# A change to a kernel

A Trainium2 kernel in Tile for eight cores. Each change is traced through the code before it is run; then its result is given, and at the end why.

## The inputs

From the reference program:

~~~python
kernel_name = 'mk_prb_d1_jaxref_r4_01d94d'
~~~

The reference program's inputs, by name, type and shape, before any split over the cores:

~~~text
L0_attn_x: bfloat16 [2, 2048, 256]
L0_attn_Wq: bfloat16 [256, 256]
L0_attn_bq: bfloat16 [256]
L0_attn_Wk: bfloat16 [256, 256]
L0_attn_bk: bfloat16 [256]
L0_attn_Wv: bfloat16 [256, 256]
L0_attn_bv: bfloat16 [256]
L0_attn_Wu: bfloat16 [256, 256]
L0_attn_bu: bfloat16 [256]
L0_attn_Wo: bfloat16 [256, 256]
L0_attn_bo: bfloat16 [256]
L0_attn_scale: bfloat16 [256]
L0_ffn_Wg: bfloat16 [8, 256]
L0_ffn_ln_scale: bfloat16 [8, 256]
L0_ffn_ln_bias: bfloat16 [8, 256]
L0_ffn_W1: bfloat16 [8, 256, 64]
L0_ffn_b1: bfloat16 [8, 64]
L0_ffn_W2: bfloat16 [8, 64, 256]
L0_ffn_b2: bfloat16 [8, 256]
~~~

## The kernel

This version passes the check below. Lines that stand in the diff are not repeated here, as marked.

~~~python
import concourse.bass as bass
from concourse import mybir
from concourse.masks import make_identity
from concourse.replica_groups import get_cc_xor_peer_info
BF = mybir.dt.bfloat16
F32 = mybir.dt.float32
ENG = mybir.EngineType
ACT = mybir.ActivationFunctionType
OP = mybir.AluOpType
AX = mybir.AxisListType
PSUM = bass.MemoryType.PSUM
BIG = -1.0e30
def input_shard_spec():
    return {"L0_attn_x": ("core_a", ("core_b", "hbm"), None)}
def kernel(tc, ins, outs):
    nc = tc.nc
    out = outs[0]
    I = {k.replace("L0_", ""): v for k, v in ins.items()}
    with (
        tc.sbuf_pool(name="sb", bufs=1) as sb,
        tc.tile_pool(name="tp", bufs=2, space=PSUM) as tp,
        tc.tile_pool(name="mm", bufs=4, space=PSUM) as mmp,
        tc.tile_pool(name="oo", bufs=1, space=PSUM) as oop,
    ):
# ... lines 25 to 30 stand in the diff
        nc.scalar.dma_start(out=xs[:, 2:4], in_=xv[:, 2:4])
        w = {}
# ... lines 33 to 334 stand in the diff
~~~

## The check

Each version is built for the chip and then run in the instruction-level simulator with its race detector on. The run must end, and the outputs must be finite and agree with the reference within bounds. A version can fail by a data race, a semaphore race, a deadlock, NaN or inf, wrong values, a read of memory that it has not written, or a refusal by the build. The simulator fills memory that was never written with NaN and refuses most reads of bytes that still belong to an earlier tile. Tile gives a tile its slot at its first write; tiles of one tag take their slots in the order in which the code first writes them, while other ready work may be reordered; a deadlock over slots is found when the kernel is built.

## Change 1, to the kernel above

~~~diff
--- before.py
+++ after.py
@@ -25,6 +25,7 @@
         T = lambda name, shape, dt=BF: sb.tile(shape, dt, name=name)
         mm = lambda shape, dt=F32: mmp.tile(shape, dt, name="mm")
         tpt = lambda shape, dt=BF: tp.tile(shape, dt, name="tp")
+        blk = lambda i: slice(i * 128, (i + 1) * 128)
         xs = T("xs", [128, 4, 256])
         xv = I["attn_x"].rearrange("b (t p) d -> p (b t) d", p=128)
         nc.sync.dma_start(out=xs[:, 0:2], in_=xv[:, 0:2])
@@ -33,302 +34,375 @@
         for n, eng in (("Wk", nc.sync), ("Wv", nc.scalar), ("Wq", nc.sync), ("Wu", nc.sync), ("Wo", nc.sync)):
             w[n] = T("w_" + n, [128, 2, 256])
             eng.dma_start(out=w[n][:], in_=I["attn_" + n].rearrange("(a p) e -> p a e", p=128))
-        sm = T("sm", [32, 256])
-        ident = T("ident", [128, 128])
-        make_identity(nc, ident[:])
-        for row, n in ((24, "attn_bq"), (25, "attn_bk"), (26, "attn_bu"), (27, "attn_scale")):
-            nc.gpsimd.dma_start(out=sm[row : row + 1, :], in_=I[n][None, :])
-        nc.gpsimd.dma_start(out=sm[0:8, :], in_=I["ffn_Wg"][:, :])
-        nc.gpsimd.dma_start(out=sm[8:16, :], in_=I["ffn_ln_scale"][:, :])
-        nc.gpsimd.dma_start(out=sm[16:24, :], in_=I["ffn_ln_bias"][:, :])
-        nc.gpsimd.dma_start(out=sm[28:32, 0:128], in_=I["ffn_b1"].rearrange("(m e) h -> m (e h)", m=4))
         w1 = T("w1", [128, 2, 8, 64])
         for h in range(2):
-            nc.sync.dma_start(
-                out=w1[:, h], in_=I["ffn_W1"][:, h * 128 : (h + 1) * 128, :].rearrange("e p c -> p e c")
-            )
+            nc.sync.dma_start(out=w1[:, h], in_=I["ffn_W1"][:, blk(h), :].rearrange("e p c -> p e c"))
         w2 = T("w2", [128, 4, 256])
         nc.sync.dma_start(out=w2[:], in_=I["ffn_W2"].rearrange("e h d -> (e h) d").rearrange("(m p) d -> p m d", p=128))
-        bv = T("bv", [1, 256])
-        nc.gpsimd.dma_start(out=bv[:], in_=I["attn_bv"][None, :])
-        b2 = T("b2", [9, 256])
-        nc.gpsimd.dma_start(out=b2[0:8, :], in_=I["ffn_b2"][:, :])
-        nc.gpsimd.dma_start(out=b2[8:9, :], in_=I["attn_bo"][None, :])
-        ones = T("ones", [128, 128])
-        nc.vector.memset(ones[:], 1.0)
-        eps = T("eps", [128, 1], F32)
-        nc.vector.memset(eps[:], 1e-5)
-        half = T("half", [128, 4], F32)
-        nc.vector.memset(half[:], 0.5)
-        cmask = T("cmask", [128, 128])
-        nc.gpsimd.affine_select(
-            out=cmask[:], in_=ones[:], pattern=[[1, 128]], compare_op=OP.is_ge, fill=0.0, base=0, channel_multiplier=-1
-        )
-        bmask = T("bmask", [128, 128])
-        nc.gpsimd.affine_select(
-            out=bmask[:].rearrange("p (a b) -> p a b", b=32),
-            in_=ones[:].rearrange("p (a b) -> p a b", b=32),
-            pattern=[[-32, 4], [0, 32]], compare_op=OP.is_ge, fill=0.0, base=0, channel_multiplier=1,
-        )
-        nc.gpsimd.affine_select(
-            out=bmask[:].rearrange("p (a b) -> p a b", b=32),
-            in_=bmask[:].rearrange("p (a b) -> p a b", b=32),
-            pattern=[[32, 4], [0, 32]], compare_op=OP.is_ge, fill=0.0, base=31, channel_multiplier=-1,
-        )
-        mneg = T("mneg", [8, 8, 64])
-        nc.gpsimd.memset(mneg[:], 0.0)
-        nc.gpsimd.affine_select(
-            out=mneg[:], in_=mneg[:], pattern=[[1, 8], [0, 64]], compare_op=OP.is_equal, fill=BIG, base=0,
-            channel_multiplier=-1,
-        )
-        tie = T("tie", [128, 4, 8], F32)
-        for e in range(8):
-            nc.gpsimd.memset(tie[:, :, e], float(8 - e))
-        ohT = T("ohT", [9, 512])
-        nc.gpsimd.memset(ohT[:], 1.0)
+        man = tc.manual_schedule(engines={ENG.PE, ENG.DVE, ENG.Activation, ENG.Pool})
+        col = tc.collective
         sin = T("sin", [128, 3, 256])
-        nc.gpsimd.memset(sin[:], 0.0)
         recv = T("recv", [128, 4, 7, 256])
-        with tc.collective(replica_groups=[list(range(8))], shared_outs=[sin[:], recv[:]], sems=5) as cc:
+        with man:
+            ones = T("ones", [128, 512])
+            nc.vector.memset(ones[:], 1.0)
+            eps = T("eps", [128, 1], F32)
+            nc.vector.memset(eps[:], 1e-5)
+            half = T("half", [128, 4], F32)
+            nc.vector.memset(half[:], 0.5)
+            ident = T("ident", [128, 128])
+            make_identity(nc, ident[:])
+            sma = T("sma", [4, 256])
+            for row, n in enumerate(("attn_bk", "attn_bq", "attn_bu", "attn_scale")):
+                nc.gpsimd.dma_start(out=sma[row : row + 1, :], in_=I[n][None, :])
+            bv = T("bv", [1, 256])
+            nc.gpsimd.dma_start(out=bv[:], in_=I["attn_bv"][None, :])
+            smb = T("smb", [28, 256])
+            nc.gpsimd.dma_start(out=smb[0:8, :], in_=I["ffn_Wg"][:, :])
+            nc.gpsimd.dma_start(out=smb[8:16, :], in_=I["ffn_ln_scale"][:, :])
+            nc.gpsimd.dma_start(out=smb[16:24, :], in_=I["ffn_ln_bias"][:, :])
+            nc.gpsimd.dma_start(out=smb[24:28, 0:128], in_=I["ffn_b1"].rearrange("(m e) h -> m (e h)", m=4))
+            b2 = T("b2", [9, 256])
+            nc.gpsimd.dma_start(out=b2[0:8, :], in_=I["ffn_b2"][:, :])
+            nc.gpsimd.dma_start(out=b2[8:9, :], in_=I["attn_bo"][None, :])
+            bmask = T("bmask", [128, 128])
+            b4 = lambda a: a.rearrange("p (a b) -> p a b", b=32)
+            nc.gpsimd.affine_select(
+                out=b4(bmask[:]), in_=b4(ones[:, 0:128]),
+                pattern=[[-32, 4], [0, 32]], compare_op=OP.is_ge, fill=0.0, base=0, channel_multiplier=1,
+            )
+            nc.gpsimd.affine_select(
+                out=b4(bmask[:]), in_=b4(bmask[:]),
+                pattern=[[32, 4], [0, 32]], compare_op=OP.is_ge, fill=0.0, base=31, channel_multiplier=-1,
+            )
+            cmask = T("cmask", [128, 128])
+            def causal(dst, src, n):
+                nc.gpsimd.affine_select(
+                    out=dst, in_=src, pattern=[[0, n], [1, 128]] if n > 1 else [[1, 128]],
+                    compare_op=OP.is_ge, fill=0.0, base=0, channel_multiplier=-1,
+                )
+            causal(cmask[:], ones[:, 0:128], 1)
+            p = tpt([128, 512], F32)
+            for _ in range(5):
+                nc.tensor.matmul(p[:], lhsT=ones[:, 0:128], rhs=ones[:], start=True, stop=True)
             st = T("st", [128, 4, 6], F32)
             mv = T("mv", [128, 4, 2], F32)
             rstd = T("rstd", [128, 4], F32)
-            rstd2 = T("rstd2", [128, 4], F32)
-            tmp4 = T("tmp4", [128, 4], F32)
-            for t in range(4):
+            xn = T("xn", [128, 4, 256])
+            xT = T("xT", [128, 2, 512])
+            xnT = T("xnT", [128, 2, 512])
+            xhT = T("xhT", [128, 2, 512])
+            wT = {n: T("wT_" + n, [128, 2, 256]) for n in ("Wk", "Wv", "Wq", "Wu", "Wo")}
+            def stats(t):
                 nc.vector.bn_stats(out=st[:, t], in_=xs[:, t])
                 nc.vector.bn_aggr(out=mv[:, t], in_=st[:, t])
-            nc.scalar.activation(rstd[:], mv[:, :, 1], ACT.Sqrt, bias=eps[:])
-            nc.vector.reciprocal(rstd[:], rstd[:])
-            xn = T("xn", [128, 4, 256])
-            for t in range(4):
-                nc.vector.tensor_scalar(xn[:, t], xs[:, t], mv[:, t, 0:1], rstd[:, t : t + 1], OP.subtract, OP.mult)
-            nc.gpsimd.tensor_tensor(tmp4[:], rstd[:], rstd[:], OP.mult)
-            nc.gpsimd.tensor_tensor(tmp4[:], tmp4[:], mv[:, :, 1], OP.mult)
-            nc.scalar.activation(rstd2[:], tmp4[:], ACT.Sqrt, bias=eps[:])
-            nc.vector.reciprocal(rstd2[:], rstd2[:])
-            nc.vector.tensor_tensor(rstd2[:], rstd2[:], rstd[:], OP.mult)
             def wtrans(n):
                 p = tpt([128, 2, 256])
                 for a in range(2):
                     for h in range(2):
-                        nc.tensor.transpose(p[:, h, a * 128 : (a + 1) * 128], w[n][:, a, h * 128 : (h + 1) * 128], ident[:])
+                        nc.tensor.transpose(p[:, h, blk(a)], w[n][:, a, blk(h)], ident[:])
                 return p
-            def xtrans(src, dst, copy):
-                p = tpt([128, 2, 512])
-                for t in range(4):
-                    for h in range(2):
-                        nc.tensor.transpose(p[:, h, t * 128 : (t + 1) * 128], src[:, t, h * 128 : (h + 1) * 128], ident[:])
-                copy(dst[:], p[:])
-            wT = {n: T("wT_" + n, [128, 2, 256]) for n in ("Wk", "Wv", "Wq", "Wu", "Wo")}
-            xT = T("xT", [128, 2, 512])
-            xnT = T("xnT", [128, 2, 512])
-            xhT = T("xhT", [128, 2, 512])
-            xtrans(xs, xT, nc.scalar.copy)
-            nc.scalar.copy(wT["Wk"][:], wtrans("Wk")[:])
-            xtrans(xn, xnT, nc.vector.tensor_copy)
-            nc.scalar.copy(wT["Wv"][:], wtrans("Wv")[:])
-            p = tpt([128, 2, 32])
+            def xtrans(src, pr):
+                p = tpt([128, 2, 256])
+                for i in range(2):
+                    for h in range(2):
+                        nc.tensor.transpose(p[:, h, blk(i)], src[:, 2 * pr + i, blk(h)], ident[:])
+                return p
+            half_cols = lambda pr: slice(pr * 256, pr * 256 + 256)
+            pair = lambda pr: slice(2 * pr, 2 * pr + 2)
+            for t in range(4):
+                stats(t)
+                if t % 2:
+                    pr = t // 2
+                    nc.scalar.activation(rstd[:, pair(pr)], mv[:, pair(pr), 1], ACT.Sqrt, bias=eps[:])
+                    p = xtrans(xs, pr)
+                    nc.scalar.copy(xT[:, :, half_cols(pr)], p[:])
+            for pr in range(2):
+                nc.vector.reciprocal(rstd[:, pair(pr)], rstd[:, pair(pr)])
+                for t in range(2 * pr, 2 * pr + 2):
+                    nc.vector.tensor_scalar(xn[:, t], xs[:, t], mv[:, t, 0:1], rstd[:, t : t + 1], OP.subtract, OP.mult)
+            rstd2 = T("rstd2", [128, 4], F32)
+            nmr2 = T("nmr2", [128, 4], F32)
+            nc.gpsimd.tensor_tensor(rstd2[:], rstd[:], rstd[:], OP.mult)
+            nc.gpsimd.tensor_tensor(rstd2[:], rstd2[:], mv[:, :, 1], OP.mult)
+            pk_ = wtrans("Wk")
+            nc.scalar.copy(wT["Wk"][:], pk_[:])
+            pv_ = wtrans("Wv")
+            nc.scalar.copy(wT["Wv"][:], pv_[:])
+            nc.scalar.activation(rstd2[:], rstd2[:], ACT.Sqrt, bias=eps[:])
+            for pr in range(2):
+                p = xtrans(xn, pr)
+                nc.vector.tensor_copy(xnT[:, :, half_cols(pr)], p[:])
+            smT = T("smT", [128, 2, 4], F32)
+            p = tpt([128, 2, 4])
             for h in range(2):
-                r = 32 if h == 0 else 28
-                nc.tensor.transpose(p[:, h, 0:r], sm[0:r, h * 128 : (h + 1) * 128], ident[0:r, 0:r])
-            smT = T("smT", [128, 2, 32], F32)
-            smB = T("smB", [128, 2, 32])
-            nc.vector.tensor_copy(smT[:, 0], p[:, 0])
-            nc.vector.tensor_copy(smT[:, 1, 0:28], p[:, 1, 0:28])
-            nc.vector.tensor_copy(smB[:, :, 0:24], p[:, :, 0:24])
-            bcol = lambda c, g: smT[:, g, c : c + 1]
+                nc.tensor.transpose(p[:, h], sma[:, blk(h)], ident[0:4, 0:4])
+            nc.vector.tensor_copy(smT[:], p[:])
+            bk_, bq_, bu_, sc_ = ([smT[:, g, c : c + 1] for g in range(2)] for c in range(4))
+            pq_ = wtrans("Wq")
+            nc.scalar.copy(wT["Wq"][:], pq_[:])
+            kT = T("kT", [128, 2, 512])
+            qT = T("qT", [128, 2, 512])
             def project(n, g):
                 p = mm([128, 512])
                 for h in range(2):
-                    nc.tensor.matmul(
-                        p[:], lhsT=wT[n][:, h, g * 128 : (g + 1) * 128], rhs=xnT[:, h], start=h == 0, stop=h == 1
-                    )
+                    nc.tensor.matmul(p[:], lhsT=wT[n][:, h, blk(g)], rhs=xnT[:, h], start=h == 0, stop=h == 1)
                 return p
-            kT = T("kT", [128, 2, 512])
-            qT = T("qT", [128, 2, 512])
-            def elu(n, col, dst, g):
+            def elu1(n, bias, g, eng):
                 p = project(n, g)
-                e = sb.tile([128, 512], F32, name="elu_e", bufs=2)
-                nc.scalar.activation(e[:], p[:], ACT.Exp, bias=bcol(col, g))
-                nc.vector.tensor_scalar(e[:], e[:], 1.0, 1.0, OP.min, OP.subtract)
-                nc.vector.scalar_tensor_tensor(dst[:, g], p[:], bcol(col, g), e[:], OP.add, OP.max)
-            for g in range(2):
-                elu("Wk", 25, kT, g)
-            nc.scalar.copy(wT["Wq"][:], wtrans("Wq")[:])
-            for g in range(2):
-                elu("Wq", 24, qT, g)
+                e = sb.tile([128, 512], F32, name=f"elu_{n}{g}")
+                nc.scalar.activation(e[:], p[:], ACT.Exp, bias=bias[g])
+                eng.tensor_scalar(e[:], e[:], 1.0, -1.0, OP.min, OP.add)
+                return p, e
+            def elu2(pe, bias, dst, g):
+                nc.vector.scalar_tensor_tensor(dst[:, g], pe[0][:], bias[g], pe[1][:], OP.add, OP.max)
             v = T("v", [128, 4, 256])
-            for tt in range(2):
+            th = T("th", [128, 4, 256])
+            kk = T("kk", [128, 4, 256])
+            def vproj(pr):
                 p = mm([128, 2, 256])
                 for i in range(2):
-                    t = 2 * tt + i
-                    for h in range(2):
-                        nc.tensor.matmul(
-                            p[:, i], lhsT=xnT[:, h, t * 128 : (t + 1) * 128], rhs=wT["Wv"][:, h], start=h == 0, stop=False
-                        )
-                    nc.tensor.matmul(p[:, i], lhsT=ones[0:1, :], rhs=bv[:], start=False, stop=True)
-                nc.scalar.activation(v[:, 2 * tt : 2 * tt + 2], p[:], ACT.Silu)
-            kk = T("kk", [128, 4, 256])
-            p = tpt([128, 4, 256])
-            for t in range(4):
-                for g in range(2):
-                    nc.tensor.transpose(p[:, t, g * 128 : (g + 1) * 128], kT[:, g, t * 128 : (t + 1) * 128], ident[:])
-            nc.vector.tensor_copy(kk[:], p[:])
+                    for h in range(2):
+                        nc.tensor.matmul(p[:, i], lhsT=xnT[:, h, blk(2 * pr + i)], rhs=wT["Wv"][:, h], start=h == 0, stop=False)
+                    nc.tensor.matmul(p[:, i], lhsT=ones[0:1, 0:128], rhs=bv[:], start=False, stop=True)
+                nc.scalar.activation(th[:, pair(pr)], p[:], ACT.Tanh, scale=0.5)
+                return p
+            def silu2(p, pr):
+                nc.vector.scalar_tensor_tensor(v[:, pair(pr)], th[:, pair(pr)], 1.0, p[:], OP.add, OP.mult)
+            def ktrans(pr):
+                p = tpt([128, 2, 256])
+                for i in range(2):
+                    for g in range(2):
+                        nc.tensor.transpose(p[:, i, blk(g)], kT[:, g, blk(2 * pr + i)], ident[:])
+                nc.scalar.copy(kk[:, pair(pr)], p[:])
+            for g in range(2):
+                elu2(elu1("Wk", bk_, g, nc.vector), bk_, kT, g)
+            pv = [vproj(pr) for pr in range(2)]
+            for pr in range(2):
+                silu2(pv[pr], pr)
+            pu_ = wtrans("Wu")
+            qe = [elu1("Wq", bq_, g, nc.gpsimd) for g in range(2)]
+            for pr in range(2):
+                ktrans(pr)
             S = T("S", [128, 256])
             L = T("L", [128, 4, 256])
-            pk = [mm([128, 2, 256]), mm([128, 2, 256])]
-            for n, po in ((4, pk[0][:, 0]), (3, pk[0][:, 1]), (2, pk[1][:, 0]), (1, pk[1][:, 1])):
+            def state(n, po):
                 for g in range(2):
-                    gs = slice(g * 128, (g + 1) * 128)
                     for t in range(n):
-                        nc.tensor.matmul(po[:, gs], lhsT=kk[:, t, gs], rhs=v[:, t, gs], start=t == 0, stop=t == n - 1)
-                dst = S[:] if n == 4 else L[:, n]
+                        nc.tensor.matmul(po[:, blk(g)], lhsT=kk[:, t, blk(g)], rhs=v[:, t, blk(g)], start=t == 0, stop=t == n - 1)
+            def mask_state(dst, po, n):
                 nc.vector.tensor_tensor(
-                    dst.rearrange("p (g c) -> p g c", g=2), po.rearrange("p (g c) -> p g c", g=2),
-                    bmask[:, None, :].to_broadcast([128, 2, 128]), OP.mult,
+                    dst.rearrange("p (n c) -> p n c", n=n), po.rearrange("p (n c) -> p n c", n=n),
+                    bmask[:, None, :].to_broadcast([128, n, 128]), OP.mult,
                 )
-            for arm in tc.SwitchCoreId([ENG.Pool], n=128):
-                r = arm.logical % 8
-                for s in range(r + 1, (r // 4) * 4 + 4):
-                    p = get_cc_xor_peer_info(arm.logical, r ^ s)
-                    cc.remote_dma(
-                        sin[:, r % 4, :], S[:], remote_sem=cc.sems[4],
-                        pid=p.peer_pid, routing_id=p.peer_routing_id, dma_engine_mask=p.peer_dma_mask,
-                    )
-                if r % 4:
-                    cc.wait_inc(cc.sems[4], 16 * (r % 4), acquire=[sin[:]])
-            nc.scalar.copy(wT["Wu"][:], wtrans("Wu")[:])
-            uT = T("uT", [128, 2, 512])
-            for g in range(2):
-                p = project("Wu", g)
-                nc.scalar.activation(uT[:, g], p[:], ACT.Silu, bias=bcol(26, g))
-            po = [oop.tile([128, 512], F32, name=f"o{g}") for g in range(2)]
-            em = T("em", [128, 2, 4, 4, 128])
-            for g in range(2):
-                ps = [mm([128, 4, 128]) for _ in range(4)]
-                for t in range(4):
-                    ts = slice(t * 128, (t + 1) * 128)
-                    for j in range(4):
-                        js = slice(32 * j, 32 * j + 32)
-                        nc.tensor.matmul(ps[j][:, t], lhsT=kT[js, g, ts], rhs=qT[js, g, ts], start=True, stop=True)
-                for j in range(4):
-                    nc.vector.tensor_tensor(
-                        em[:, g, j], ps[j][:], cmask[:, None, :].to_broadcast([128, 4, 128]), OP.mult
-                    )
-                for t in range(4):
-                    for j in range(4):
-                        nc.tensor.matmul(
-                            po[g][32 * j : 32 * j + 32, t * 128 : (t + 1) * 128],
-                            lhsT=v[:, t, g * 128 + 32 * j : g * 128 + 32 * j + 32], rhs=em[:, g, j, t],
-                            start=t == 0, stop=False,
-                        )
-                for t in range(1, 4):
-                    ts = slice(t * 128, (t + 1) * 128)
-                    nc.tensor.matmul(po[g][:, ts], lhsT=L[:, t, g * 128 : (g + 1) * 128], rhs=qT[:, g, ts], start=False, stop=False)
-            xh = T("xh", [128, 4, 256])
-            for t in range(4):
-                nc.vector.tensor_scalar(xh[:, t], xs[:, t], mv[:, t, 0:1], rstd2[:, t : t + 1], OP.subtract, OP.mult)
-            xtrans(xh, xhT, nc.scalar.copy)
-            p = mm([128, 5, 8])
-            for h in range(2):
-                nc.tensor.matmul(p[:, 4], lhsT=ones[:], rhs=smB[:, h, 0:8], start=h == 0, stop=h == 1)
-            sw = T("sw", [128, 8], F32)
-            nc.vector.tensor_scalar(sw[:], p[:, 4], -1.0, None, OP.mult)
-            lg = T("lg", [128, 4, 8], F32)
-            for t in range(4):
-                for h in range(2):
-                    nc.tensor.matmul(
-                        p[:, t], lhsT=xT[:, h, t * 128 : (t + 1) * 128], rhs=smB[:, h, 0:8], start=h == 0, stop=h == 1
-                    )
-            for t in range(4):
-                nc.vector.scalar_tensor_tensor(lg[:, t], sw[:], mv[:, t, 0:1], p[:, t], OP.mult, OP.add)
-            mx = T("mx", [128, 4], F32)
-            oh = T("oh", [128, 4, 8])
-            bc = lambda a: a[:, :, None].to_broadcast([128, 4, 8])
-            nc.vector.tensor_reduce(mx[:], lg[:], AX.X, OP.max)
-            nc.vector.tensor_tensor(lg[:], lg[:], bc(mx), OP.is_equal)
-            nc.vector.tensor_tensor(lg[:], lg[:], tie[:], OP.mult)
-            nc.vector.tensor_reduce(mx[:], lg[:], AX.X, OP.max)
-            nc.vector.tensor_tensor(oh[:], lg[:], bc(mx), OP.is_equal)
-            p = tpt([8, 512])
-            for t in range(4):
-                nc.tensor.transpose(p[:, t * 128 : (t + 1) * 128], oh[:, t], ident[:])
-            nc.vector.tensor_copy(ohT[0:8], p[:])
-            w1s = T("w1s", [128, 2, 8, 64])
-            for h in range(2):
-                nc.gpsimd.tensor_tensor(
-                    w1s[:, h], w1[:, h], smB[:, h, 8:16, None].to_broadcast([128, 8, 64]), OP.mult
-                )
-            pb = mm([128, 4])
-            for e in range(8):
-                for h in range(2):
-                    nc.tensor.matmul(
-                        pb[64 * (e % 2) : 64 * (e % 2) + 64, e // 2 : e // 2 + 1],
-                        lhsT=w1[:, h, e], rhs=smB[:, h, 16 + e : 17 + e], start=h == 0, stop=h == 1,
-                    )
-            b1e = T("b1e", [128, 4], F32)
-            nc.vector.tensor_tensor(b1e[:], pb[:], smT[:, 0, 28:32], OP.add)
-            hT = T("hT", [128, 4, 512])
-            for m in range(4):
-                p = mm([128, 512])
-                for h in range(2):
-                    nc.tensor.matmul(
-                        p[:], lhsT=w1s[:, h, 2 * m : 2 * m + 2], rhs=xhT[:, h], start=h == 0, stop=False
-                    )
-                nc.tensor.matmul(p[:], lhsT=mneg[:, 2 * m : 2 * m + 2], rhs=ohT[0:8], start=False, stop=True)
-                nc.scalar.activation(hT[:, m], p[:], ACT.Gelu, bias=b1e[:, m : m + 1])
-            rs = T("rs", [128, 4, 256], F32)
-            for t in range(4):
-                p = mm([128, 256])
-                for m in range(4):
-                    nc.tensor.matmul(p[:], lhsT=hT[:, m, t * 128 : (t + 1) * 128], rhs=w2[:, m], start=m == 0, stop=False)
-                nc.tensor.matmul(p[:], lhsT=ohT[:, t * 128 : (t + 1) * 128], rhs=b2[:], start=False, stop=True)
-                nc.vector.tensor_tensor(rs[:, t], p[:], xs[:, t], OP.add)
-            pw = wtrans("Wo")
-            for g in range(2):
-                nc.vector.tensor_scalar(wT["Wo"][:, g], pw[:, g], bcol(27, g), None, OP.mult)
-            sp = T("sp", [128, 256])
-            nc.vector.tensor_tensor(sp[:], sin[:, 0], sin[:, 1], OP.add)
-            nc.vector.tensor_tensor(sp[:], sp[:], sin[:, 2], OP.add)
-            sq = T("sq", [128, 2, 512])
-            uo = T("uo", [128, 2, 512])
-            for g in range(2):
-                nc.tensor.matmul(po[g][:], lhsT=sp[:, g * 128 : (g + 1) * 128], rhs=qT[:, g], start=False, stop=True)
-                nc.scalar.activation(sq[:, g], po[g][:], ACT.Square)
-                nc.vector.tensor_tensor(uo[:, g], po[g][:], uT[:, g], OP.mult)
-            pss = mm([128, 4])
-            for t in range(4):
+            with col(replica_groups=[list(range(8))], shared_outs=[sin[:], recv[:]], sems=5) as cc:
+                nc.gpsimd.memset(sin[:], 0.0)
+                pS = mm([128, 256])
+                state(4, pS[:])
+                mask_state(S[:], pS[:], 2)
                 for g in range(2):
-                    nc.tensor.matmul(
-                        pss[:, t : t + 1], lhsT=sq[:, g, t * 128 : (t + 1) * 128], rhs=ones[:, 0:1], start=g == 0, stop=g == 1
-                    )
-            rr = T("rr", [128, 4], F32)
-            nc.vector.tensor_scalar(rr[:], pss[:], 1.0 / 256.0, None, OP.mult)
-            nc.gpsimd.tensor_tensor(rr[:], rr[:], half[:], OP.pow)
-            nc.vector.tensor_scalar(rr[:], rr[:], 1e-8, None, OP.add)
-            nc.vector.reciprocal(rr[:], rr[:])
-            res = T("res", [128, 4, 256])
-            for t in range(4):
-                p = mm([128, 256])
-                for g in range(2):
-                    nc.tensor.matmul(
-                        p[:], lhsT=uo[:, g, t * 128 : (t + 1) * 128], rhs=wT["Wo"][:, g], start=g == 0, stop=g == 1
-                    )
-                nc.vector.scalar_tensor_tensor(res[:, t], p[:], rr[:, t : t + 1], rs[:, t], OP.mult, OP.add)
-            o = out.rearrange("b (c t p) d -> p t (b c) d", p=128, t=4)
-            for arm in tc.SwitchCoreId([ENG.Pool, ENG.SP], n=128):
-                r = arm.logical % 8
-                if r:
-                    p = get_cc_xor_peer_info(arm.logical, r)
-                    for t in range(4):
+                    elu2(qe[g], bq_, qT, g)
+                for arm in tc.SwitchCoreId([ENG.Pool], n=128):
+                    r = arm.logical % 8
+                    for s in range(r + 1, (r // 4) * 4 + 4):
+                        p = get_cc_xor_peer_info(arm.logical, r ^ s)
                         cc.remote_dma(
-                            recv[:, t, r - 1, :], res[:, t], remote_sem=cc.sems[t],
+                            sin[:, r % 4, :], S[:], remote_sem=cc.sems[4],
                             pid=p.peer_pid, routing_id=p.peer_routing_id, dma_engine_mask=p.peer_dma_mask,
                         )
-                else:
-                    for t in range(4):
-                        cc.wait_inc(cc.sems[t], 3 * 16 + 4 * 8, acquire=[recv[:, t]])
-                    for t in range(4):
-                        nc.sync.dma_start(out=o[:, t, 0, :], in_=res[:, t])
-                        nc.sync.dma_start(out=o[:, t, 1:8, :], in_=recv[:, t])
+                    if r % 4:
+                        cc.wait_inc(cc.sems[4], 16 * (r % 4), acquire=[sin[:]])
+                nc.scalar.copy(wT["Wu"][:], pu_[:])
+                pL = mm([128, 2, 256])
+                for n in (1, 2):
+                    state(n, pL[:, n - 1])
+                mask_state(L[:, 1:3].rearrange("p n c -> p (n c)"), pL[:].rearrange("p n c -> p (n c)"), 4)
+                em = T("em", [128, 2, 4, 4, 128])
+                po = [oop.tile([128, 2, 256], F32, name=f"o{pr}") for pr in range(2)]
+                def energies(pr):
+                    ps = [mm([128, 2, 2, 128]) for _ in range(4)]
+                    for i in range(2):
+                        for g in range(2):
+                            for j in range(4):
+                                js = slice(32 * j, 32 * j + 32)
+                                ts = blk(2 * pr + i)
+                                nc.tensor.matmul(ps[j][:, i, g], lhsT=kT[js, g, ts], rhs=qT[js, g, ts], start=True, stop=True)
+                    f = lambda j: ps[j][:].rearrange("p i g n -> p (i g) n")
+                    for j in (2, 3):
+                        nc.scalar.copy(em[:, pr, j], f(j))
+                        causal(em[:, pr, j], em[:, pr, j], 4)
+                    for j in (0, 1):
+                        nc.vector.tensor_tensor(
+                            em[:, pr, j], f(j), cmask[:, None, :].to_broadcast([128, 4, 128]), OP.mult
+                        )
+                def attend(pr):
+                    for i in range(2):
+                        for g in range(2):
+                            for j in range(4):
+                                nc.tensor.matmul(
+                                    po[pr][32 * j : 32 * j + 32, g, blk(i)],
+                                    lhsT=v[:, 2 * pr + i, g * 128 + 32 * j : g * 128 + 32 * j + 32],
+                                    rhs=em[:, pr, j, 2 * i + g], start=i == 0 and g == 0, stop=False,
+                                )
+                    for i in range(2):
+                        t = 2 * pr + i
+                        if t:
+                            for g in range(2):
+                                nc.tensor.matmul(
+                                    po[pr][:, g, blk(i)], lhsT=L[:, t, blk(g)], rhs=qT[:, g, blk(t)], start=False, stop=False
+                                )
+                energies(0)
+                pL3 = mm([128, 256])
+                state(3, pL3[:])
+                mask_state(L[:, 3], pL3[:], 2)
+                uT = T("uT", [128, 2, 512])
+                for g in range(2):
+                    p = project("Wu", g)
+                    nc.scalar.activation(uT[:, g], p[:], ACT.Silu, bias=bu_[g])
+                smbT = T("smbT", [128, 2, 24])
+                b1T = T("b1T", [128, 4], F32)
+                p = tpt([128, 2, 28])
+                for h in range(2):
+                    r = 28 if h == 0 else 24
+                    nc.tensor.transpose(p[:, h, 0:r], smb[0:r, blk(h)], ident[0:r, 0:r])
+                nc.vector.tensor_copy(smbT[:], p[:, :, 0:24])
+                nc.vector.tensor_copy(b1T[:], p[:, 0, 24:28])
+                attend(0)
+                pl = mm([128, 5, 8])
+                for h in range(2):
+                    nc.tensor.matmul(pl[:, 4], lhsT=ones[:, 0:128], rhs=smbT[:, h, 0:8], start=h == 0, stop=h == 1)
+                for t in range(4):
+                    for h in range(2):
+                        nc.tensor.matmul(pl[:, t], lhsT=xT[:, h, blk(t)], rhs=smbT[:, h, 0:8], start=h == 0, stop=h == 1)
+                energies(1)
+                sw = T("sw", [128, 8], F32)
+                nc.vector.tensor_scalar(sw[:], pl[:, 4], -1.0, None, OP.mult)
+                lg = T("lg", [128, 4, 8], F32)
+                for t in range(4):
+                    nc.vector.scalar_tensor_tensor(lg[:, t], sw[:], mv[:, t, 0:1], pl[:, t], OP.mult, OP.add)
+                mx = T("mx", [128, 4], F32)
+                oh = T("oh", [128, 4, 8])
+                bc = lambda a: a[:, :, None].to_broadcast([128, 4, 8])
+                tie = T("tie", [128, 4, 8], F32)
+                for e in range(8):
+                    nc.gpsimd.memset(tie[:, :, e], float(8 - e))
+                nc.vector.tensor_reduce(mx[:], lg[:], AX.X, OP.max)
+                nc.vector.tensor_tensor(lg[:], lg[:], bc(mx), OP.is_equal)
+                nc.vector.tensor_tensor(lg[:], lg[:], tie[:], OP.mult)
+                nc.vector.tensor_reduce(mx[:], lg[:], AX.X, OP.max)
+                nc.vector.tensor_tensor(oh[:], lg[:], bc(mx), OP.is_equal)
+                ohT = T("ohT", [9, 512])
+                nc.gpsimd.memset(ohT[:], 1.0)
+                mneg = T("mneg", [8, 8, 64])
+                nc.gpsimd.memset(mneg[:], 0.0)
+                nc.gpsimd.affine_select(
+                    out=mneg[:], in_=mneg[:], pattern=[[1, 8], [0, 64]], compare_op=OP.is_equal, fill=BIG, base=0,
+                    channel_multiplier=-1,
+                )
+                nc.vector.reciprocal(rstd2[:], rstd2[:])
+                nc.vector.tensor_tensor(rstd2[:], rstd2[:], rstd[:], OP.mult)
+                nc.vector.scalar_tensor_tensor(nmr2[:], mv[:, :, 0], -1.0, rstd2[:], OP.mult, OP.mult)
+                xh = T("xh", [128, 4, 256])
+                w1s = T("w1s", [128, 2, 8, 64])
+                for t in range(4):
+                    nc.gpsimd.tensor_scalar(xh[:, t], xs[:, t], rstd2[:, t : t + 1], nmr2[:, t : t + 1], OP.mult, OP.add)
+                for h in range(2):
+                    nc.gpsimd.tensor_tensor(w1s[:, h], w1[:, h], smbT[:, h, 8:16, None].to_broadcast([128, 8, 64]), OP.mult)
+                for pr in range(2):
+                    p = xtrans(xh, pr)
+                    nc.scalar.copy(xhT[:, :, half_cols(pr)], p[:])
+                attend(1)
+                p = tpt([8, 512])
+                for t in range(4):
+                    nc.tensor.transpose(p[:, blk(t)], oh[:, t], ident[:])
+                nc.vector.tensor_copy(ohT[0:8], p[:])
+                pb = mm([128, 4])
+                for e in range(8):
+                    for h in range(2):
+                        nc.tensor.matmul(
+                            pb[64 * (e % 2) : 64 * (e % 2) + 64, e // 2 : e // 2 + 1],
+                            lhsT=w1[:, h, e], rhs=smbT[:, h, 16 + e : 17 + e], start=h == 0, stop=h == 1,
+                        )
+                b1e = T("b1e", [128, 4], F32)
+                nc.vector.tensor_tensor(b1e[:], pb[:], b1T[:], OP.add)
+                pw = wtrans("Wo")
+                for g in range(2):
+                    nc.vector.tensor_scalar(wT["Wo"][:, g], pw[:, g], sc_[g], None, OP.mult)
+                sp = T("sp", [128, 256])
+                nc.vector.tensor_tensor(sp[:], sin[:, 0], sin[:, 1], OP.add)
+                nc.vector.tensor_tensor(sp[:], sp[:], sin[:, 2], OP.add)
+                hT = T("hT", [128, 4, 512])
+                for m in range(4):
+                    p = mm([128, 512])
+                    for h in range(2):
+                        nc.tensor.matmul(p[:], lhsT=w1s[:, h, 2 * m : 2 * m + 2], rhs=xhT[:, h], start=h == 0, stop=False)
+                    nc.tensor.matmul(p[:], lhsT=mneg[:, 2 * m : 2 * m + 2], rhs=ohT[0:8], start=False, stop=True)
+                    nc.scalar.activation(hT[:, m], p[:], ACT.Gelu, bias=b1e[:, m : m + 1])
+                sq = T("sq", [128, 2, 2, 256])
+                uo = T("uo", [128, 2, 2, 256])
+                rr = [T(f"rr{pr}", [128, 2], F32) for pr in range(2)]
+                rs = T("rs", [128, 4, 256], F32)
+                res = T("res", [128, 4, 256])
+                def earlier(pr):
+                    for g in range(2):
+                        nc.tensor.matmul(
+                            po[pr][:, g], lhsT=sp[:, blk(g)], rhs=qT[:, g, half_cols(pr)], start=False, stop=g == 1
+                        )
+                    nc.scalar.activation(sq[:, pr], po[pr][:], ACT.Square)
+                    nc.vector.tensor_tensor(uo[:, pr], po[pr][:], uT[:, :, half_cols(pr)], OP.mult)
+                def rms(pr):
+                    p = mm([128, 2])
+                    for i in range(2):
+                        for g in range(2):
+                            nc.tensor.matmul(p[:, i : i + 1], lhsT=sq[:, pr, g, blk(i)], rhs=ones[:, 0:1], start=g == 0, stop=g == 1)
+                    r = rr[pr]
+                    nc.vector.tensor_scalar(r[:], p[:], 1.0 / 256.0, None, OP.mult)
+                    nc.gpsimd.tensor_tensor(r[:], r[:], half[:, 0:2], OP.pow)
+                    nc.vector.tensor_scalar(r[:], r[:], 2e-8, None, OP.add)
+                    nc.vector.reciprocal(r[:], r[:])
+                def experts_out(pr):
+                    p = mm([128, 2, 256])
+                    for i in range(2):
+                        t = 2 * pr + i
+                        for m in range(4):
+                            nc.tensor.matmul(p[:, i], lhsT=hT[:, m, blk(t)], rhs=w2[:, m], start=m == 0, stop=False)
+                        nc.tensor.matmul(p[:, i], lhsT=ohT[:, blk(t)], rhs=b2[:], start=False, stop=False)
+                        nc.tensor.matmul(p[:, i], lhsT=ident[:], rhs=xs[:, t], start=False, stop=True)
+                    nc.scalar.copy(rs[:, pair(pr)], p[:])
+                def final(pr):
+                    p = mm([128, 2, 256])
+                    for i in range(2):
+                        t = 2 * pr + i
+                        for g in range(2):
+                            nc.tensor.matmul(p[:, i], lhsT=uo[:, pr, g, blk(i)], rhs=wT["Wo"][:, g], start=g == 0, stop=g == 1)
+                    for i in range(2):
+                        t = 2 * pr + i
+                        nc.vector.scalar_tensor_tensor(res[:, t], p[:, i], rr[pr][:, i : i + 1], rs[:, t], OP.mult, OP.add)
+                o = out.rearrange("b (c t p) d -> p t (b c) d", p=128, t=4)
+                def gather(pr):
+                    ts = range(2 * pr, 2 * pr + 2)
+                    for arm in tc.SwitchCoreId([ENG.Pool, ENG.SP], n=128):
+                        r = arm.logical % 8
+                        if r:
+                            p = get_cc_xor_peer_info(arm.logical, r)
+                            for t in ts:
+                                cc.remote_dma(
+                                    recv[:, t, r - 1, :], res[:, t], remote_sem=cc.sems[t],
+                                    pid=p.peer_pid, routing_id=p.peer_routing_id, dma_engine_mask=p.peer_dma_mask,
+                                )
+                        else:
+                            for t in ts:
+                                cc.wait_inc(cc.sems[t], 3 * 16 + 4 * 8, acquire=[recv[:, t]])
+                            for t in ts:
+                                nc.sync.dma_start(out=o[:, t, 0, :], in_=res[:, t])
+                                nc.sync.dma_start(out=o[:, t, 1:8, :], in_=recv[:, t])
+                earlier(0)
+                rms(0)
+                earlier(1)
+                rms(1)
+                experts_out(0)
+                final(0)
+                gather(0)
+                experts_out(1)
+                final(1)
+                gather(1)
~~~

### Trace

1. Hunks in order.
 - Hunk 1 adds `blk(i)`, a 128-wide slice.
 - Hunk 2 rewrites the body under `man = tc.manual_schedule(engines={PE, DVE, Activation, Pool})`.
   - Setup: `sm` is split into `sma` [4,256] and `smb` [28,256]; `ones` grows to [128,512]; five warm-up matmuls write one `tp` tile.
   - Norm and transposes: now done per pair of t, as [128,2,256] `tp` tiles.
   - Projections: `elu1`/`elu2` split, Silu of v through Tanh, `pu_` held in `tp`.
   - Collective: `sin` zeroing, S, the exchange, then L in `pL` and `pL3`.
   - Attention: `energies(pr)` with four `mm` tiles, `attend(pr)`, `po` per pair in `oo`.
   - Gate: `pl` in `mm`, written before `energies(1)` and read after it.
   - Tail: experts, `earlier`, `rms`, `final`, and `gather` per pair, on sems 0..4.

2. PSUM space. `tp` has 2 slots, `mm` 4, and `oo` has two names with 1 slot each: 8 slots, the 8 banks. The largest tiles, [128,512] F32, [128,2,2,128] F32 and `po` [128,2,256] F32, are 2 KiB per partition. One bank each holds.

3. Row names. `sma` rows are bk, bq, bu, scale, and `smT` columns 0..3 become `bk_, bq_, bu_, sc_` in that order. `smb` rows 0:8 Wg, 8:16 ln_scale, 16:24 ln_bias, 24:28 b1. For h=0, r=28; for h=1, r=24. `smbT` reads 0:24 of both halves and `b1T` reads 24:28 of half 0 only, so no unwritten column is read.

4. Values of v. `th = tanh(0.5x)`, then `(th + 1) * p` gives 2·silu(x). S, L and the attention output are therefore all doubled. The rms divides the factor out, and its additive term goes from 1e-8 to 2e-8, which matches. Scale agrees.

5. `has_written` in `po`. `attend` has `start=i == 0 and g == 0`, so for each j one matmul clears the bank on quadrant j, and the other three (i,g) write disjoint columns with the bits clear. The Trainium skill's PSUM page states that such a first-only clear lets later groups overwrite. Then L for t>0 and `sp` accumulate. This closes, where a start on each g would have been the danger only for an open group.

6. Slots in `tp` around `pu_`. `pu_ = wtrans("Wu")` stays live until `nc.scalar.copy(wT["Wu"][:], pu_[:])`, after the exchange. Meanwhile `ktrans(0)` takes the other slot and its `nc.scalar.copy(kk...)` frees it; `ktrans(1)` takes it again. Slots come from a free pool, so one slot suffices. No other `tp` tile is written before `pu_` is copied. Closes.

7. Slots in `mm` up to `energies(0)`. Wk g0 and g1 are each finished by `elu2` in place. `pv[0]`, `pv[1]` are freed by `silu2`. `qe[0]`, `qe[1]` hold two; `pS` a third, freed by `mask_state(S...)`; then `elu2(qe[g]...)` frees two. `pL` is freed by its `mask_state`. At `energies(0)` every earlier reader stands earlier in the text, so four slots become free and ps[0..3] take them. `pL3` and the two Wu projections follow the readers of ps[0..3]. All of this closes.

8. Slots in `mm` at the gate. Order in the text: `pl = mm([128, 5, 8])`, its ten matmuls, `energies(1)`, then `nc.vector.tensor_scalar(sw[:], pl[:, 4], ...)` and four `scalar_tensor_tensor` reading `pl[:, t]`. The last read of `pl` is thus after the whole of `energies(1)`. Could five tiles be wanted at once? `energies(1)` makes `ps = [mm(...) for _ in range(4)]` under the same tag "mm". PE writes for i=0, g=0: ps[0][:,0,0], ps[1][:,0,0], ps[2][:,0,0], then ps[3][:,0,0]. With `pl` holding one slot, ps[0..2] take the remaining three, and ps[3] has none.

9. Who can release a slot for ps[3]?
 - ps[0] and ps[1]: read by DVE as `f(j)`, the whole [i,g] range. That needs the matmuls for (0,1), (1,0), (1,1), which stand behind ps[3][:,0,0] on PE.
 - ps[2]: read by `nc.scalar.copy(em[:, pr, j], f(j))`, equally needing (0,1), (1,0), (1,1), behind the same matmul.
 - `pl`: read by DVE in `sw` and `lg`. On DVE these stand behind the two `tensor_tensor` of `energies(1)`, which wait for ps[0] and ps[1] complete.

10. Does anything let DVE take `sw` first? Its data is ready: `pl[:, 4]` is written by PE before `energies(1)`. A free scheduler would take `sw` and the four `lg` ops early, `pl` would be released, and ps[3] would get its slot. But the body lies in `with man:`, built from `tc.manual_schedule(engines={ENG.PE, ENG.DVE, ENG.Activation, ENG.Pool})`, and the definition of that call is not printed. Its name and list of engines indicate that these engines keep the written order, and the careful hand interleaving of the new body makes sense only so. In that reading PE waits at ps[3], DVE waits at em for j=0, and `sw` waits behind it: a cycle. It would be met on every core, since this part stands outside the `SwitchCoreId` arms.

11. Correction test of the count in step 8: could `pl` lie elsewhere? `mm` is `mmp.tile(shape, dt, name="mm")` for every shape, and `bufs=4` on "mm" is unchanged. The Wu projections are already released by their Silu, so they neither help nor add. Live at ps[3]: pl, ps[0], ps[1], ps[2], four of four. The count stands. `energies(0)` had no such companion tile, so it does not show the same trouble.

12. Remaining places, briefly.
 - Exchange: core r waits `16 * (r % 4)` on sems[4], with r%4 senders at 16 each; `sin` is zeroed in the collective before S is sent. Counts agree.
 - Gather: the root waits `3 * 16 + 4 * 8` on each of sems[t], as in the old text, one semaphore per t; pair 0 uses sems 0,1 and pair 1 uses 2,3. Root's Pool waits for peers that do not wait on the root there.
 - Pool operands: `elu1` with `nc.gpsimd` touches only `e` in SBUF; `causal` on `em` follows the ACT copy into SBUF; `xh` and `w1s` are in SBUF. None reads PSUM, which the Trainium skill's PSUM page forbids to GpSimd.
 - DVE reads of PSUM: `silu2` takes `th` from SBUF and `p` from PSUM, one PSUM tensor only. Legal.
 - Tail `mm`: per call, `rms`, `experts_out` and `final` are each consumed before a fifth is wanted.

13. Weighing. Values, counts and operands close; the one fault is the slot cycle between `pl` and the four tiles of `energies(1)`, certain if the listed engines keep written order. A slot cycle is found at the build, before any run. The remaining doubt is whether `manual_schedule` lets DVE take `sw` ahead. Forecast: a deadlock over "mm" slots.

Verdict before the run: it deadlocks (chance of passing: 13 in 100).

### Result

The version deadlocked.

~~~text
concourse.bass_interp.DeadlockException: Deadlock detected!
Tile mm_712 (needed by I-716, InstMatmult from kernel.py::229) is waiting for a slot of tag 'mm' (without tag= or offset=, a tile's tag is its name) of pool 'mm' (bufs=4); all of that tag's slots are held by mm_698, mm_709, mm_710, mm_711.
If the tiles on a line above must be live at the same time, raise bufs= for their tag or give some of them another tag.
Core 0, ins I-717, InstMatmult from kernel.py::229 deadlocked waiting for instruction I-716, InstMatmult from kernel.py::229 to start in instruction I-717
Core 0, ins I-718, InstMatmult from kernel.py::229 deadlocked waiting for instruction I-717, InstMatmult from kernel.py::229 to start in instruction I-718
Core 0, ins I-723, InstMatmult from kernel.py::229 deadlocked waiting for instruction I-722, InstMatmult from kernels/tile_own_6
~~~

## Trying a fix

Steps 8 to 10 found it: mm_698 is `pl`, mm_709 to mm_711 are ps[0..2], mm_712 is ps[3], wanted by I-716. Reading `pl` before `energies(1)` frees its slot. Likely second slip, mended too: zeroing `sin` inside the collective leaves peers' writes unordered against it.

~~~diff
--- before.py
+++ after.py
@@ -196,6 +196,6 @@
                     bmask[:, None, :].to_broadcast([128, n, 128]), OP.mult,
                 )
+            nc.gpsimd.memset(sin[:], 0.0)
             with col(replica_groups=[list(range(8))], shared_outs=[sin[:], recv[:]], sems=5) as cc:
-                nc.gpsimd.memset(sin[:], 0.0)
                 pS = mm([128, 256])
                 state(4, pS[:])
@@ -275,5 +275,4 @@
                     for h in range(2):
                         nc.tensor.matmul(pl[:, t], lhsT=xT[:, h, blk(t)], rhs=smbT[:, h, 0:8], start=h == 0, stop=h == 1)
-                energies(1)
                 sw = T("sw", [128, 8], F32)
                 nc.vector.tensor_scalar(sw[:], pl[:, 4], -1.0, None, OP.mult)
@@ -281,4 +280,5 @@
                 for t in range(4):
                     nc.vector.scalar_tensor_tensor(lg[:, t], sw[:], mv[:, t, 0:1], pl[:, t], OP.mult, OP.add)
+                energies(1)
                 mx = T("mx", [128, 4], F32)
                 oh = T("oh", [128, 4, 8])
~~~

The five DVE reads of `pl` now precede `energies(1)` and need only earlier PE and DVE work, so all four "mm" slots can come free for ps[0..3]. Later tiles have their readers ahead of the next need, and no tile is added. The `sin` memset returns to its old side of the collective. The remaining risk is a race or wrong value in the tail that the build error hid; a pass is expected. Chance of passing: 82 in 100.

The patched version passed the check.

The run confirms that the patched version builds and passes; it was not run on a chip. The patch cures the slot cycle for the check. It gives up only the written placement of `energies(1)` ahead of the five reads of `pl`. The `sin` hunk was never run alone, so neither the second slip nor its cure is proven; the try rightly calls it likely.

## Why change 1 failed

Where a later first write needs the slot that a tile holds, every read of that tile must be able to run without that write having run. Here the reads of `pl` stood on DVE behind reads of ps[0] and ps[1], which needed matmuls behind the first write of ps[3]. The rule comes from the code and the message: five live tiles, four slots. That the listed engines keep written order is implied by the message and stated by no printed line. The earlier kernel was protected because its gate tile was written after both energy groups and read by the lines that follow.

On a chip. The build stops while the instructions are being ordered, so no program exists and nothing reaches a chip.

The trace in hindsight. The forecast was right, by the right cause: step 9 with the count of step 8. Step 10 guessed that the listed engines keep written order; the result supports that guess.

False in step 12: "Root's Pool waits for peers". By default `cc.wait_inc` executes nothing and holds no engine; accesses to `recv[:, t]` wait, here the SP `dma_start` reads.

Step 12 also closed `sin` on "zeroed in the collective before S is sent". That orders a core's own sends only. Change 1 moved the memset from before the collective to inside it, where nothing printed orders it against a peer's write into this core's `sin`: a likely race, which no run tested alone. The patched version zeroes `sin` before entering. Step 13 is therefore too strong where it says that the slot cycle is "the one fault".

Step 1 gives the gather "sems 0..4"; it uses `cc.sems[0]` to `cc.sems[3]`, and `cc.sems[4]` belongs to the exchange of S.

To carry over. When interleaving phases under `manual_schedule`, count per tag the tiles written but not yet fully read at each new first write. If that write would make more than `bufs` live, at least one held tile must have all its remaining reads able to run without it; if each has a read that waits, through data or engine order, for that write, a cycle closes.
